# A change to a kernel

A Trainium2 kernel in raw Bass. Each change is traced through the code before it is run; then its result is given, and at the end why.

## The inputs

From the reference program:

~~~python
kernel_name = 'mk_decoder_postln_d1_seqx_r8_951b7f'
~~~

The reference program's inputs, by name, type and shape:

~~~text
x: float32 [32, 64, 256]
ctx_512: float32 [32, 64, 64]
L0_attn_Wq: float32 [256, 256]
L0_attn_Wk: float32 [256, 256]
L0_attn_Wv: float32 [256, 256]
L0_attn_Wg: float32 [256, 256]
L0_attn_Wp: float32 [256, 256]
L0_xattn_Wq: float32 [2048, 256]
L0_xattn_w_kc_q: float32 [16, 128, 192]
L0_xattn_w_kc_kv: float32 [16, 128, 64]
L0_xattn_W_qr: float32 [16, 192, 64]
L0_xattn_W_kr: float32 [16, 64, 64]
L0_xattn_Wo: float32 [256, 2048]
L0_ffn_gate_weight: float32 [32, 256]
L0_ffn_gate_up_proj: float32 [32, 192, 256]
L0_ffn_down_proj: float32 [32, 256, 96]
L0_ffn_layer_alpha: float32 []
~~~

## The kernel

This version passes the check below. Parts that the changes do not touch are left out, as marked.

~~~python
from contextlib import ExitStack
import numpy as np
import concourse.bass as bass
from concourse import mybir
F32 = mybir.dt.float32
F32R = mybir.dt.float32r
I32 = mybir.dt.int32
ALU = mybir.AluOpType
ACT = mybir.ActivationFunctionType
AX = mybir.AxisListType.X
P = 128
D = 256
KC = D // P
SEQ = 64
TOKENS = 32 * SEQ
TILES = 4
BT = TILES * P
BLOCKS = TOKENS // BT
SEQS = BT // SEQ
PAIRS = 8
DC = 64
DQ = 192
HALF = DQ // 2
EXPERTS = 32
INTER = 96
TOPK = 8
TAU = 0.05
GROUP = 4
ROWS = GROUP * INTER // P
SHARE = INTER // ROWS
GROUPS = EXPERTS // GROUP
GW = GROUP * INTER
LN_EPS = 1e-5
RMS_EPS = float(np.finfo(np.float32).eps)
RSQRT_SEED = 1597463007.0
def build(nc, a, out, c_dram):
    ctx = ExitStack()
    sb = lambda stack, name, shape, dt=F32: stack.enter_context(nc.sbuf_tensor(name, shape, dt))
    sem = lambda name: ctx.enter_context(nc.semaphore(name))
# ... lines 40 to 86 left out
    flat = roped[:, :, :, :].rearrange("p a b n -> p (a b n)")
    at = flat[:, 0:2048].rearrange("p (k r s) -> p k r s", k=2, s=P)
    ct = flat[:, 2048:3072].rearrange("p (r s) -> p r s", s=P)
    raw_wq = lq[:, :, :].rearrange("p r n -> p (r n)").rearrange("p (h c) -> p h c", h=16)
    raw_kcq = flat[:, 0:3072].rearrange("p (h q) -> p h q", h=16)
    x2f = x2T_all[:, :, :].rearrange("p c n -> p (c n)")
    l_qr = x2f[:, 0:2048].rearrange("p (r k n) -> p r k n", r=PAIRS, k=4)
    r_kr = x2f[:, 2048:2560].rearrange("p (r n) -> p r n", r=PAIRS)
    raw_wo = x2f.rearrange("p (h n) -> p h n", h=16)
    raw_kv = prod[:, 0:2, :].rearrange("p a n -> p (a n)").rearrange("p (h d) -> p h d", h=16)
    raw_w = [w.rearrange("p (c n) -> p c n", n=D)
             for w in (prod[:, 2, :], prod[:, 3, :], roped[:, 1, 2, :], roped[:, 1, 3, :])]
    att.close()
    ffn = ExitStack()
    f_raw = sb(ffn, "f_raw", [P, 2, KC * 2 * GW + ROWS * D])
    f_hi = sb(ffn, "f_hi", [P, 2, KC * 2 * GW + ROWS * D], F32R)
    f_lo = sb(ffn, "f_lo", [P, 2, KC * 2 * GW + ROWS * D], F32R)
    cT = sb(ffn, "cT", [P, TOKENS])
    cb = sb(ffn, "cb", [P, 2, TOKENS])
    y_hi = sb(ffn, "y_hi", [P, KC, TOKENS], F32R)
    y_lo = sb(ffn, "y_lo", [P, KC, TOKENS], F32R)
    sg = sb(ffn, "sg", [P, 2, BT])
    su = sb(ffn, "su", [P, 2, BT])
    hc = sb(ffn, "hc", [P, 2, BT])
    h_hi = sb(ffn, "h_hi", [P, 3, BT], F32R)
    h_lo = sb(ffn, "h_lo", [P, 3, BT], F32R)
    res = sb(ffn, "res", [P, BLOCKS, TILES, D])
    fst = sb(ffn, "fst", [P, TILES, 6])
    fsm = sb(ffn, "fsm", [P, 24])
    fscale = sb(ffn, "fscale", [P, BLOCKS, 2, TILES])
    fmv = fsm[:, 0:8].rearrange("p (t c) -> p t c", c=2)
    fnt = fsm[:, 8:20].rearrange("p (k t) -> p k t", t=4)
    ffn.close()
    acc = x2T_all
    GU = KC * 2 * GW
    def gate_up(w, kc, gu, j):
        o = (kc * 2 + gu) * GW + j * P
        return w[:, o:o + P]
    def down(w, j, m):
        o = GU + j * D + m * P
        return w[:, o:o + P]
    ps = ctx.enter_context(nc.psum_tensor("ps", [P, 8, 512], F32))
    bank = lambda i: ps[:, i, :]
    KV_BANKS = (3, 5)
    LOGITS = ps[:, 5, 0:TILES * EXPERTS]
    m_bank = lambda g, h: 4 + (g + h) % 2
    q_bank = lambda p, h: (6 if p < PAIRS - 1 else 2, 7)[h]
    LAST_LOGITS = ps[:, 4, 0:TILES * EXPERTS]
    s_ident, s_tables = sem("ident_loaded"), sem("tables_loaded")
    s_raw0 = [sem(f"raw_w{c}_loaded") for c in "qkvg"]
    s_const, s_raw1, s_raw2, s_raw3 = map(sem, ("const_loaded", "raw_a_loaded", "raw_m_loaded", "raw_u_loaded"))
    s_whi, s_wlo = sem("w_hi_ready"), sem("w_lo_ready")
    s_zero = sem("zeros_ready")
    s_aps, s_ahi, s_alo = sem("a_in_psum"), sem("a_hi_ready"), sem("a_lo_ready")
    s_mps, s_m = sem("m_in_psum"), sem("m_ready")
    s_ups, s_u = sem("u_in_psum"), sem("u_ready")
    s_xb, s_xbfree = sem("x_loaded"), sem("x_buffer_free")
    s_kv, s_kvfree = sem("kv_loaded"), sem("kv_buffer_free")
    s_ss = sem("square_sums_ready")
# ... lines 146 to 168 left out
    s_own_v, s_kprod = sem("vector_own_steps"), sem("kv_products_ready")
# ... lines 170 to 177 left out
    s_hhi, s_hlo = sem("hidden_hi_ready"), sem("hidden_lo_ready")
    s_d, s_acc = sem("down_step_done"), sem("accumulated")
    s_res_end = sem("last_tiles_ready")
    s_ft, s_scale, s_res, s_out = sem("ffn_out_in_psum"), sem("final_scale_ready"), sem("result_ready"), sem("result_stored")
    class Own:
        def __init__(self, eng, s):
            self.eng, self.s, self.n = eng, s, 0
        def step(self, ins):
            ins.then_inc(self.s, 1)
            self.n += 1
            return self.n
        def need(self, n=None):
            self.eng.wait_ge(self.s, self.n if n is None else n)
        def restart(self):
            self.need()
            self.eng.sem_clear(self.s)
            self.n = 0
    def split_matmuls(pe, dst, l_hi, l_lo, r_hi, r_lo, first, last, check=False):
        pe.matmul(dst, l_hi, r_hi, start=first, stop=False, skip_group_check=check)
        pe.matmul(dst, l_hi, r_lo, start=False, stop=False, skip_group_check=check)
        return pe.matmul(dst, l_lo, r_hi, start=False, stop=last, skip_group_check=check)
    def rsqrt(dve, own, value, y, t, half=None):
        own.need()
        own.step(dve.tensor_scalar(y.bitcast(I32), value.bitcast(I32), -0.5, RSQRT_SEED, ALU.mult, ALU.add))
        for _ in range(3):
            own.need()
            if half is not None:
                own.step(dve.scalar_tensor_tensor(out=t, in0=y, scalar=half, in1=y, op0=ALU.mult, op1=ALU.mult))
            else:
                own.step(dve.tensor_tensor(t, y, y, ALU.mult))
                own.need()
                own.step(dve.scalar_tensor_tensor(out=t, in0=t, scalar=-0.5, in1=value, op0=ALU.mult, op1=ALU.mult))
            own.need()
            own.step(dve.scalar_tensor_tensor(out=y, in0=t, scalar=1.5, in1=y, op0=ALU.add, op1=ALU.mult))
    STEPS = 2 * BLOCKS * ROWS
    NB = 2 * BLOCKS
    def place(k):
        return k // (BLOCKS * ROWS) % 2, k // ROWS % BLOCKS, k % ROWS
    cols = lambda n: slice(n * BT, (n + 1) * BT)
    def over_groups(eng, body):
        body(0, True, False)
        with eng.Fori(0, GROUPS // 2 - 2) as i:
            body(i + 1, False, False)
        body(GROUPS // 2 - 1, False, True)
    C_BANKS = (6, 7, 5, 4)
    def turn_c(pe, n):
        if n == LAST:
            pe.wait_ge(s_c, BLOCKS)
        else:
            pe.wait_ge(s_kept, 32 * LAST + 1)
        for t in range(TILES):
            src = rt[:, 3, t, :] if n == LAST else c_all[:, TILES * n + t, :]
            mm = pe.transpose(ps[0:EXPERTS, C_BANKS[n], t * P:(t + 1) * P], src, ident[:])
        mm.then_inc(s_ctp, 1)
    def cT_out(act, n):
        act.wait_ge(s_q, 24 * BLOCKS)
        act.wait_ge(s_ctp, n + 1)
        act.activation(cT[0:EXPERTS, cols(n)], ps[0:EXPERTS, C_BANKS[n], :], ACT.Copy).then_inc(s_cT, 1)
    def y_hi_out(act, n):
        src = x2T[:] if n == LAST else x2T_all[:, :, cols(n)]
        if n == LAST:
            act.wait_ge(s_x2T, 4 * BLOCKS)
        else:
            act.wait_ge(s_q, 24 * BLOCKS)
            act.wait_ge(s_kept, 32 * LAST + 1)
        act.activation(y_hi[:, :, cols(n)], src, ACT.Copy).then_inc(s_yhi, 1)
    def y_lo_out(pool, n):
        src = x2T[:] if n == LAST else x2T_all[:, :, cols(n)]
        pool.wait_ge(s_yhi, n + 1)
        pool.tensor_tensor(y_lo[:, :, cols(n)], src, y_hi[:, :, cols(n)].bitcast(F32), ALU.subtract).then_inc(s_ylo, 1)
    def f_hi_out(act, w, part):
        s = slice(part * 768, (part + 1) * 768)
        act.activation(f_hi[:, w, s], f_raw[:, w, s], ACT.Copy).then_inc(s_fhi, 1)
    def f_lo_out(pool, w, g):
        pool.wait_ge(s_fhi, g * 3 + 3)
        pool.tensor_tensor(f_lo[:, w], f_raw[:, w], f_hi[:, w].bitcast(F32), ALU.subtract).then_inc(s_flo, 1)
    F_PARTS = 6
    F_LO_STEPS = (5, 15)
    def f_lo_part(dve, w, g, part):
        dve.wait_ge(s_fhi, g * 3 + part // 2 + 1)
        s = slice(part * 384, (part + 1) * 384)
        ins = dve.tensor_tensor(f_lo[:, w, s], f_raw[:, w, s], f_hi[:, w, s].bitcast(F32), ALU.subtract)
        if part == F_PARTS - 1:
            ins.then_inc(s_flo, 1)
    def h_lo_out(eng, done, k, used=True):
        eng.wait_ge(s_hhi, done + 1)
        if used:
            eng.wait_ge(s_d, done - 2)
        if eng is nc.gpsimd and k == POOL_STEP:
            eng.wait_ge(s_hlo, done)
        eng.tensor_tensor(h_lo[:, k % 3], hc[:, k % 2], h_hi[:, k % 3].bitcast(F32), ALU.subtract).then_inc(s_hlo, 1)
    TURN_C = 7
    X2_STEP, LOGITS_STEP, ROUTE_STEPS = 0, 1, (1, 2, 3, 4, 5, 6)
    FINAL_BANKS = (4, 4, 0, 2)
    POOL_STEP = 17
    FINAL_STEP = 18
    def final_sum(n):
        f = FINAL_BANKS[n]
        return ps[:, f:f + 2, :].rearrange("p k (t d) -> p (k t) d", d=D)
    def ffn_scalar(act, x2T_out):
        def body(it, first, last):
            base = it * STEPS
            def hi(k):
                act.wait_ge(s_hc, base + k + 1)
                if not first or k >= 3:
                    act.wait_ge(s_d, base + k - 2)
                act.activation(h_hi[:, k % 3], hc[:, k % 2], ACT.Copy).then_inc(s_hhi, 1)
            for k in range(STEPS):
                act.wait_ge(s_g, base + k + 1)
                if not first or k >= 2:
                    act.wait_ge(s_su, base + k - 1)
                act.activation(sg[:, k % 2], bank(2 * (k % 2)), ACT.Silu).then_inc(s_sg, 1)
                if not first or k >= 1:
                    hi(k - 1)
                if first and k == X2_STEP:
                    x2T_out(LAST, 2, 7)
                    x2T_out(LAST, 3, 5)
                if first and k == LOGITS_STEP:
                    act.wait_ge(s_lsub, BLOCKS)
                    act.activation(rt[:, 1], rt[:, 0], ACT.Exp).then_inc(s_lexp, 1)
                if first and k == 3:
                    y_hi_out(act, LAST)
                if first and k == TURN_C:
                    cT_out(act, LAST)
                if 4 <= k < 7:
                    if k == 4:
                        act.wait_ge(s_fload[1], it * 32 + 32)
                    f_hi_out(act, 1, k - 4)
                if 14 <= k < 17 and not last:
                    if k == 14:
                        act.wait_ge(s_fload[0], it * 32 + 64)
                        act.wait_ge(s_d, base + STEPS // 2)
                    f_hi_out(act, 0, k - 14)
                if last and k == FINAL_STEP + 3:
                    final_apply(0)
            if last:
                hi(STEPS - 1)
                final_apply(1)
                final_apply(2)
                final_apply(3)
        def final_apply(n):
            y = final_sum(n)
            act.wait_ge(s_scale, n + 1)
            for t in range(2 if n == LAST else TILES):
                act.activation(res[:, n, t], y[:, t], ACT.Identity, bias=fscale[:, n, 1, t:t + 1],
                               scale=fscale[:, n, 0, t:t + 1]).then_inc(s_res, 1)
        over_groups(act, body)
    def ffn_pool(pool):
        y_lo_out(pool, LAST)
        for k in range(POOL_STEP, STEPS):
            h_lo_out(pool, (GROUPS // 2 - 1) * STEPS + k, k)
    def ffn_sync(sp, keep_x2):
        def load(w, g):
            sp.dma_start(f_raw[:, w, 0:GU], a["L0_ffn_gate_up_proj"][g]).then_inc(s_fload[w], 16)
            sp.dma_start(f_raw[:, w, GU:], a["L0_ffn_down_proj"][g]).then_inc(s_fload[w], 16)
        def load_c(w, g, n):
            rows = c_dram[g, :, cols(n)].unsqueeze(1).broadcast_to((GROUP, SHARE, BT))
            sp.dma_start(cb[:, w, cols(n)], rows).then_inc(s_cb[w][n], 16)
        def store_c(n):
            sp.wait_ge(s_cT, n + 1)
            sp.dma_start(c_dram.rearrange("g e t -> (g e) t")[:, cols(n)], cT[0:EXPERTS, cols(n)]).then_inc(s_cdram, 16)
            sp.wait_ge(s_cdram, 16 * n + 16)
            load_c(0, 0, n)
            load_c(1, 1, n)
        sp.wait_ge(s_qr, PAIRS * BLOCKS)
        sp.wait_ge(s_q, 24 * BLOCKS)
        sp.wait_ge(s_kept, 32 * LAST + 1)
        load(0, 0)
        load(1, 1)
        for n in range(LAST):
            store_c(n)
        keep_x2(LAST)
        store_c(LAST)
        with sp.Fori(0, GROUPS // 2 - 1) as it:
            for w in range(2):
                sp.wait_ge(s_flo, 2 * it + w + 1)
                load(w, 2 * it + w + 2)
            for w in range(2):
                for n in range(BLOCKS):
                    sp.wait_ge(s_hc, it * STEPS + w * (STEPS // 2) + ROWS * (n + 1))
                    load_c(w, 2 * it + w + 2, n)
        for n in range(BLOCKS):
            sp.wait_ge(s_res, TILES * (n + 1) - 2 * (n == LAST))
            if n == LAST:
                sp.wait_ge(s_res_end, 2)
            sp.dma_start(out[n], res[:, n]).then_inc(s_out, 16)
        sp.wait_ge(s_out, 16 * BLOCKS)
    def ffn_vector(dve, own, shift_logits, route):
        dve.sem_inc(s_acc, 1)
        def final_norm(n, part):
            y = final_sum(n)
            own.need()
            if part == 0:
                dve.wait_ge(s_ft, n + 1)
                for t in range(TILES):
                    own.step(dve.bn_stats(fst[:, t, :], y[:, t]))
            else:
                for t in range(TILES):
                    own.step(dve.bn_aggr(fmv[:, t, :], fst[:, t, :]))
                own.need()
                own.step(dve.tensor_scalar(fnt[:, 0], fmv[:, :, 1], LN_EPS, None, ALU.add))
                rsqrt(dve, own, fnt[:, 0], fscale[:, n, 0], fnt[:, 2])
                own.need()
                dve.scalar_tensor_tensor(out=fscale[:, n, 1], in0=fmv[:, :, 0], scalar=-1.0, in1=fscale[:, n, 0],
                                         op0=ALU.mult, op1=ALU.mult).then_inc(s_scale, 1)
                dve.wait_ge(s_scale, n + 1)
        def body(it, first, last):
            base = it * STEPS
            def lo(k):
                h_lo_out(dve, base + k, k, not first or k >= 3)
            def accumulate(nb):
                n = nb % BLOCKS
                if first and nb == LAST:
                    dve.wait_ge(s_kept, 32 * LAST + 17)
                dve.wait_ge(s_d, base + ROWS * (nb + 1))
                dve.wait_ge(s_acc, it * NB + nb + 1)
                dve.tensor_tensor(acc[:, :, cols(n)], acc[:, :, cols(n)], ps[:, 6:8, :], ALU.add).then_inc(s_acc, 1)
            for k in range(STEPS):
                if (k - 5) % ROWS == 0 and (not first or k >= 5):
                    accumulate((k - 5) // ROWS)
                w, n, j = place(k)
                dve.wait_ge(s_sg, base + k + 1)
                dve.wait_ge(s_up, base + k + 1)
                dve.tensor_tensor(su[:, k % 2], sg[:, k % 2], bank(2 * (k % 2) + 1), ALU.mult).then_inc(s_su, 1)
                if j == 0:
                    dve.wait_ge(s_cb[w][n], it * 16 + 16)
                if last and k >= POOL_STEP + 2:
                    dve.wait_ge(s_hlo, base + k - 1)
                dve.wait_ge(s_su, base + k + 1)
                dve.tensor_tensor(hc[:, k % 2], su[:, k % 2], cb[:, w, cols(n)], ALU.mult).then_inc(s_hc, 1)
                if (not first or k >= 1) and not (last and k > POOL_STEP):
                    lo(k - 1)
                if 0 <= k - F_LO_STEPS[0] < F_PARTS:
                    f_lo_part(dve, 1, 2 * it + 1, k - F_LO_STEPS[0])
                if 0 <= k - F_LO_STEPS[1] < F_PARTS and not last:
                    f_lo_part(dve, 0, 2 * it + 2, k - F_LO_STEPS[1])
                if first and k == LOGITS_STEP:
                    shift_logits(LAST, LAST_LOGITS)
                if first and k in ROUTE_STEPS:
                    route(LAST, ROUTE_STEPS.index(k))
                if last and k in (FINAL_STEP + 1, FINAL_STEP + 2):
                    final_norm(0, k - FINAL_STEP - 1)
                if last and k == FINAL_STEP + 4:
                    final_norm(1, 0)
            if last:
                final_norm(1, 1)
                final_norm(2, 0)
                accumulate(NB - 1)
                final_norm(2, 1)
                final_norm(3, 0)
                final_norm(3, 1)
                y = final_sum(LAST)
                for t in (2, 3):
                    dve.tensor_scalar(res[:, LAST, t], y[:, t], fmv[:, t, 0:1], fscale[:, LAST, 0, t:t + 1],
                                      ALU.subtract, ALU.mult).then_inc(s_res_end, 1)
        over_groups(dve, body)
    def ffn_tensor(pe, turn_x2, logits):
        def body(it, first, last):
            base = it * STEPS
            def up(k):
                w, n, j = place(k)
                f = 2 * (k % 2)
                if k % (STEPS // 2) == 0:
                    pe.wait_ge(s_fhi, 3 * (2 * it + w) + 3)
                    pe.wait_ge(s_flo, 2 * it + w + 1)
                if first and j == 0 and k < BLOCKS * ROWS:
                    pe.wait_ge(s_ylo, n + 1)
                if first and k == 0:
                    pe.wait_ge(s_sub, 8 * BLOCKS)
                if first and k == 1:
                    pe.wait_ge(s_at, 4 * BLOCKS)
                if not first or k >= 2:
                    pe.wait_ge(s_su, base + k - 1)
                for gu, s in ((0, s_g), (1, s_up)):
                    for kc in range(KC):
                        mm = split_matmuls(pe, bank(f + gu), gate_up(f_hi[:, w], kc, gu, j), gate_up(f_lo[:, w], kc, gu, j),
                                           y_hi[:, kc, cols(n)], y_lo[:, kc, cols(n)], kc == 0, kc == KC - 1)
                    mm.then_inc(s, 1)
            def dn(k):
                w, n, j = place(k)
                pe.wait_ge(s_hlo, base + k + 1)
                if first and k == 0:
                    pe.wait_ge(s_r2, 4 * BLOCKS)
                    pe.wait_ge(s_x2T, 4 * BLOCKS)
                if j == 0:
                    pe.wait_ge(s_acc, it * NB + k // ROWS + 1)
                for m in range(KC):
                    mm = split_matmuls(pe, bank(6 + m), down(f_hi[:, w], j, m), down(f_lo[:, w], j, m),
                                       h_hi[:, k % 3], h_lo[:, k % 3], j == 0, j == ROWS - 1)
                mm.then_inc(s_d, 1)
            def turn_out(n):
                pe.wait_ge(s_acc, GROUPS * BLOCKS - BLOCKS + n + 2)
                if n == 1:
                    pe.wait_ge(s_res, TILES)
                if n >= 2:
                    pe.wait_ge(s_su, GROUPS * BLOCKS * ROWS + n - LAST)
                f = FINAL_BANKS[n]
                for t in range(TILES):
                    for m in range(KC):
                        c = n * BT + t * P
                        mm = pe.transpose(ps[:, f + t // 2, (t % 2) * D + m * P:(t % 2) * D + (m + 1) * P],
                                          acc[:, m, c:c + P], ident[:])
                mm.then_inc(s_ft, 1)
            for k in range(STEPS):
                up(k)
                if not first or k >= 2:
                    dn(k - 2)
                if first and k == X2_STEP:
                    pe.wait_ge(s_x2T, 4 * BLOCKS - 2)
                    turn_x2(LAST, 2, 7)
                    pe.wait_ge(s_ct, 8 * BLOCKS)
                    turn_x2(LAST, 3, 5)
                if first and k == LOGITS_STEP:
                    logits(LAST, LAST_LOGITS)
                if first and k == TURN_C:
                    turn_c(pe, LAST)
                if last and k == FINAL_STEP:
                    turn_out(0)
                if last and k == FINAL_STEP + 3:
                    turn_out(1)
            if last:
                dn(STEPS - 2)
                turn_out(2)
                dn(STEPS - 1)
                turn_out(3)
        over_groups(pe, body)
    block = ctx.enter_context(nc.Block())
    LAST = BLOCKS - 1
    def over_blocks(linear, pairs, cross):
        linear(0)
        pairs(0, False, True)
        for b in range(LAST):
            cross(b, True)
            pairs(b + 1, True, b + 1 < LAST)
        cross(LAST, False)
    @block.sync
    def _(sp):
        def load_x(b):
            sp.dma_start(xb[:], a["x"][b]).then_inc(s_xb, 16)
        def load_kv(b):
            for h in range(2):
                sp.dma_start(kv[64 * h:64 * h + 64, :, :], a["ctx_512"][b]).then_inc(s_kv, 16)
        load_x(0)
        sp.dma_start(ident[:], a["ident"]).then_inc(s_ident, 16)
        for i, name in enumerate(("L0_attn_Wq", "L0_attn_Wk", "L0_attn_Wv", "L0_attn_Wg")):
            sp.dma_start(raw_w[i], a[name]).then_inc(s_raw0[i], 16)
        sp.dma_start(x2f[:, 0:2048], a["L0_xattn_W_qr"]).then_inc(s_raw2, 16)
# ... lines 525 to 537 left out
        def keep_x2(b):
            sp.wait_ge(s_x2T, 4 * b + 4)
            sp.dma_start(x2T_all[:, :, bass.ts(b, BT)], x2T[:]).then_inc(s_kept, 16)
        def keep_c(b):
            sp.wait_ge(s_c, b + 1)
            sp.dma_start(c_all[:, bass.ts(b, TILES), :], rt[:, 3, :, :]).then_inc(s_kept, 16)
        def next_kv(b):
            sp.wait_ge(s_bd, 2 * b + 2)
            load_kv(b + 1)
        def next_x(b):
            sp.wait_ge(s_r1, 2 * b + 2)
            load_x(b + 1)
# ... lines 550 to 558 left out
    def _(pool):
# ... lines 560 to 563 left out
        def rope_kv(b):
            pool.wait_ge(s_kv, 32 * b + 32)
            for lo, src in ((0, 32), (32, 0)):
                sink = ropek[:, 1, lo:lo + 32].unsqueeze(1).broadcast_to((P, SEQS, 32))
                pool.tensor_tensor(kt[:, :, lo:lo + 32], kv[:, :, src:src + 32], sink, ALU.mult).then_inc(s_kprod, 1)
            pool.wait_ge(s_kprod, 3 * b + 2)
            pool.tensor_tensor(kv[:], kv[:], cosk, ALU.mult).then_inc(s_kprod, 1)
        def diagonal(b):
            pool.wait_ge(s_kprod, 3 * b + 3)
            for h in range(2):
                r = slice(64 * h, 64 * h + 64)
                if h:
                    pool.wait_ge(s_bd, 2 * b + 1)
                pool.tensor_tensor(bd[r, :, 64 * h:64 * h + 64], kv[r], kt[r], ALU.add).then_inc(s_bd, 1)
            pool.wait_ge(s_bd, 2 * b + 2)
        def linear(b):
            rope_kv(b)
            diagonal(b)
        def pairs(b, later, following):
            if later:
                pool.wait_ge(s_uo, 4 * b)
            for p in range(PAIRS):
                for k in range(2):
                    pool.wait_ge(s_rp, 24 * b + 3 * p + k + 1)
                    if p >= 2 and k == 0:
                        pool.wait_ge(s_qr, 8 * b + p - 1)
                    pool.tensor_tensor(roped[:, p % 2, k], prod[:, 2 * k], prod[:, 2 * k + 1], ALU.add)\
                        .then_inc(s_rope, 1)
        def cross(b, following):
            if following:
                rope_kv(b + 1)
                pool.wait_ge(s_seqfree, b + 1)
                diagonal(b + 1)
            else:
                for n in range(LAST):
                    y_lo_out(pool, n)
                    if n == 0:
                        f_lo_out(pool, 0, 0)
# ... lines 602 to 604 left out
    def _(act):
        def squares(b):
            act.wait_ge(s_xb, 16 * b + 16)
            for t in range(TILES):
                act.activation(xn[:, t], xb[:, t], ACT.Square, accum_out=ss[:, t:t + 1]).then_inc(s_ss, 1)
        def xT_hi_out(b, m, s_in, s_done):
            act.wait_ge(s_in, 2 * b + m + 1)
            act.activation(xT_hi[:, m], bank((6, 7)[m]), ACT.Copy).then_inc(s_done, 1)
        def tanh(b, i):
            act.wait_ge(s_pj, 8 * b + i + 1)
            act.activation(qkgv[:, (0, 1, 2, 3, 6, 7, 4, 5)[i]], bank(6 + i % 2), ACT.Tanh, scale=0.5).then_inc(s_th, 1)
        def x2T_out(b, t, f):
            act.wait_ge(s_x2t, 4 * b + t + 1)
            if t == 0:
                act.wait_ge(s_kept, 32 * b + 1)
            act.activation(x2T[:, :, t * P:(t + 1) * P],
                           ps[:, f, 0:KC * P].rearrange("p (c s) -> p c s", c=KC), ACT.Copy).then_inc(s_x2T, 1)
        def bdT_out(b, i):
            act.wait_ge(s_bdt, 2 * b + i + 1)
            act.activation(bdT[:, 4 * i:4 * i + 4, :].rearrange("p s n -> p (s n)"), bank(KV_BANKS[i]), ACT.Copy)\
                .then_inc(s_bdT, 1)
        def a_hi_out(k):
            p, kc = k // KC, k % KC
            act.wait_ge(s_aps, k + 1)
            act.activation(a_hi[:, kc, p, :], ps[:, k % 4, 0:384], ACT.Copy).then_inc(s_ahi, 1)
        def linear(b):
            squares(b)
            def w_hi_out(i):
                act.wait_ge(s_raw0[i], 16)
                act.activation(w_hi[:, i], raw_w[i], ACT.Copy).then_inc(s_whi, 1)
# ... lines 635 to 663 left out
        def pairs(b, later, following):
            act.wait_ge(s_x1, 4 * b + 4)
            if later:
                x2T_out(b - 1, 2, 5)
            else:
                act.activation(x1[:], xn[:], ACT.Copy).then_inc(s_x1c, 1)
            for p in range(PAIRS):
                act.wait_ge(s_qr, 8 * b + p + 1)
                if p < PAIRS - 1:
                    act.activation(lq[:, p].rearrange("p (h n) -> p h n", h=2), ps[:, 6:8, 0:256], ACT.Copy)\
                        .then_inc(s_lq, 1)
                else:
                    act.activation(lq[:, p, 0:256], ps[:, q_bank(p, 0), 0:256], ACT.Copy)
                    act.activation(lq[:, p, 256:512], ps[:, q_bank(p, 1), 0:256], ACT.Copy).then_inc(s_lq, 1)
# ... lines 678 to 686 left out
        def cross(b, following):
            n = b + 1
            def expo(t):
                for i in range(2):
                    w = e[:, t % 2, i * 512:(i + 1) * 512]
                    act.wait_ge(s_sub, 8 * b + 2 * t + i + 1)
                    act.activation(w, w, ACT.Exp).then_inc(s_exp, 1)
            def turned(t):
                act.wait_ge(s_tp, 4 * b + t + 1)
                act.activation(at[:, t % 2], ps[:, 2:4, :].rearrange("p k (r s) -> p (k r) s", s=P), ACT.Copy)\
                    .then_inc(s_at, 1)
            def context(t):
                for h in range(2):
                    act.wait_ge(s_av, 8 * b + 2 * t + h + 1)
                    act.activation(ct[:, :, 64 * h:64 * h + 64], bank(4 + h).rearrange("p (r s) -> p r s", s=SEQ),
                                   ACT.Copy).then_inc(s_ct, 1)
            xout = lambda t: x2T_out(b, t, 5 if following else 7)
            if following:
                xT_hi_out(n, 0, s_xt, s_xthi)
# ... lines 706 to 731 left out
                bdT_out(n, 1)
            else:
                for m in range(LAST):
                    cT_out(act, m)
# ... lines 736 to 759 left out
    def _(dve):
        own = Own(dve, s_own_v)
        bc = lambda x, n: x.unsqueeze(2).broadcast_to((P, x.shape[1], n))
        def norm_rows(src, t0, n, s_done):
            for t in range(t0, t0 + n):
                own.step(dve.bn_stats(stats[:, t, :], src[:, t]))
            own.need()
            for t in range(t0, t0 + n):
                own.step(dve.bn_aggr(mv[:, t, :], stats[:, t, :]))
            own.need()
            val, y, w = (nt[:, k, t0:t0 + n] for k in range(3))
            own.step(dve.tensor_scalar(val, mv[:, t0:t0 + n, 1], LN_EPS, None, ALU.add))
            if n == 1:
                own.step(dve.tensor_scalar(half, mv[:, t0:t0 + n, 1], LN_EPS, -0.5, ALU.add, ALU.mult))
            rsqrt(dve, own, val, y, w, half if n == 1 else None)
            own.need()
            for t in range(t0, t0 + n):
                dve.tensor_scalar(src[:, t], src[:, t], mv[:, t, 0:1], nt[:, 1, t:t + 1], ALU.subtract, ALU.mult)\
                    .then_inc(s_done, 1)
        def rms(b):
            dve.wait_ge(s_ss, 4 * b + 4)
            own.need()
            own.step(dve.tensor_scalar(nt[:, 0], ss, 1.0 / D, RMS_EPS, ALU.mult, ALU.add))
            rsqrt(dve, own, nt[:, 0], nt[:, 1], nt[:, 2])
            own.need()
            for t in range(TILES):
                dve.tensor_scalar(xn[:, t], xb[:, t], nt[:, 1, t:t + 1], None, ALU.mult).then_inc(s_xn, 1)
        def xT_lo_out(b, m, s_in, s_done):
            dve.wait_ge(s_in, 2 * b + m + 1)
            dve.tensor_tensor(xT_lo[:, m], bank(6 + m), xT_hi[:, m].bitcast(F32), ALU.subtract).then_inc(s_done, 1)
        def silu(b, i):
            dve.wait_ge(s_th, 8 * b + i + 1)
            dst = qkgv[:, (0, 1, 2, 3, 6, 7)[i]]
            dve.scalar_tensor_tensor(out=dst, in0=dst, scalar=1.0, in1=bank(6 + i % 2), op0=ALU.add, op1=ALU.mult)\
                .then_inc(s_pa, 1)
        def masked(b):
            dve.wait_ge(s_st, b + 1)
            dve.tensor_tensor(st[:].rearrange("p (t n) -> p t n", n=P), bank(6).rearrange("p (t n) -> p t n", n=P),
                              mask[:].unsqueeze(1).broadcast_to((P, TILES, P)), ALU.mult).then_inc(s_sm, 1)
        def gated(b, m):
            dve.wait_ge(s_ot, 2 * b + m + 1)
            dve.scalar_tensor_tensor(out=gT[:, m], in0=gT[:, m], scalar=1.0, in1=bank((7, 6)[m]),
                                     op0=ALU.add, op1=ALU.mult).then_inc(s_og, 1)
        def residual1(b, i):
            dve.wait_ge(s_y, 2 * b + i + 1)
            dve.scalar_tensor_tensor(
                out=xn[:, 2 * i:2 * i + 2], in0=bank(7 - i).rearrange("p (t n) -> p t n", n=D), scalar=1.0 / 16,
                in1=xb[:, 2 * i:2 * i + 2], op0=ALU.mult, op1=ALU.add).then_inc(s_r1, 1)
        def norm1(b):
            dve.wait_ge(s_r1, 2 * b + 2)
            own.need()
            norm_rows(xn, 0, TILES, s_x1)
        def a_lo_out(k):
            p, kc = k // KC, k % KC
            dve.wait_ge(s_ahi, k + 1)
            dve.tensor_tensor(a_lo[:, kc, p, :], ps[:, k % 4, 0:384], a_hi[:, kc, p, :].bitcast(F32), ALU.subtract)\
                .then_inc(s_alo, 1)
        def linear(b):
            rms(b)
            def w_lo_out(i):
                dve.wait_ge(s_whi, i + 1)
                dve.tensor_tensor(w_lo[:, i], raw_w[i], w_hi[:, i].bitcast(F32), ALU.subtract).then_inc(s_wlo, 1)
            w_lo_out(0)
            xT_lo_out(b, 0, s_xthi, s_xtlo)
# ... lines 824 to 843 left out
            dve.wait_ge(s_tables, 4 * 16)
            own.step(dve.tensor_scalar(neg, alpha[:], 0.0, None, ALU.is_lt))
            own.restart()
        t64 = lambda ap: ap.rearrange("p (s n) -> p s n", n=SEQ)
        def times(dst, src, table):
            return dve.tensor_tensor(
                t64(dst), t64(bank(src)), ropeq[:, table, :].unsqueeze(1).broadcast_to((P, SEQS, SEQ)), ALU.mult)
        def pairs(b, later, following):
            own.need()
            for p in range(PAIRS):
# ... lines 854 to 856 left out
                for k in range(3):
                    if k < 2:
# ... lines 859 to 862 left out
                        times(prod[:, 2 * k + 1], f + 1 - k, 2 * k + 1).then_inc(s_rp, 1)
                    else:
                        if p >= 2:
                            dve.wait_ge(s_qr, 8 * b + p - 1)
# ... lines 867 to 878 left out
        def shift(b, t):
# ... lines 880 to 883 left out
            for i in range(2):
# ... lines 885 to 889 left out
                own.need()
                dve.tensor_tensor(heads(e[:, t % 2, i * 512:(i + 1) * 512]), sc, bc(m, SEQ), ALU.subtract)\
                    .then_inc(s_sub, 1)
        def normalise(b, t, halves=(0, 1)):
            for i in halves:
                dve.wait_ge(s_exp, 8 * b + 2 * t + i + 1)
                w = heads(e[:, t % 2, i * 512:(i + 1) * 512])
                own.need()
                own.step(dve.tensor_reduce(sm[:, 0, 8 * i:8 * i + 8], w, AX, ALU.add))
                own.need()
                own.step(dve.reciprocal(sm[:, 1, 8 * i:8 * i + 8], sm[:, 0, 8 * i:8 * i + 8]))
                own.need()
                dve.tensor_tensor(w, w, bc(sm[:, 1, 8 * i:8 * i + 8], SEQ), ALU.mult).then_inc(s_nrm, 1)
        def residual2(b, t, f):
            dve.wait_ge(s_uo, 4 * b + t + 1)
            if t == 0:
                dve.wait_ge(s_x1c, b + 1)
            dve.tensor_tensor(x1[:, t], ps[:, f, 0:D], x1[:, t], ALU.add).then_inc(s_r2, 1)
        def norm2(b, t):
            dve.wait_ge(s_r2, 4 * b + t + 1)
            own.need()
            norm_rows(x1, t, 1, s_x2)
# ... lines 912 to 914 left out
        def tt(o, x, y, op):
            own.need()
            own.step(dve.tensor_tensor(o, x, y, op))
        def red(o, x, op):
            own.need()
            own.step(dve.tensor_reduce(o, x, AX, op))
        def shift_logits(b, place):
            lg = place.rearrange("p (t x) -> p t x", x=EXPERTS)
            dve.wait_ge(s_lg, b + 1)
            red(row(0), lg, ALU.max)
            own.need()
            dve.tensor_tensor(r0, lg, rb(0), ALU.subtract).then_inc(s_lsub, 1)
        def route(b, part):
            if part == 0:
                dve.wait_ge(s_lexp, b + 1)
                red(row(1), r1, ALU.add)
                own.need()
                own.step(dve.reciprocal(row(2), row(1)))
                tt(r0, r1, rb(2), ALU.mult)
            elif part == 1:
                own.need()
                for t in range(TILES):
                    own.step(dve.max(top[:, t, :], r0[:, t]))
                own.need()
                for t in range(TILES):
                    own.step(dve.match_replace(r1[:, t], top[:, t, :], r0[:, t], -1.0))
                own.need()
                own.step(dve.scalar_tensor_tensor(out=r2, in0=r1, scalar=0.0, in1=r0, op0=ALU.is_lt, op1=ALU.mult))
            elif part == 2:
                red(row(0), r2, ALU.add)
                own.step(dve.tensor_tensor(row(3), top[:, :, 7], neg.broadcast_to((P, TILES)), ALU.mult))
                own.step(dve.tensor_scalar(rs[:, 4, 0:1], neg, -1.0, 1.0, ALU.mult, ALU.add))
                own.need()
                own.step(dve.tensor_scalar(row(1), row(0), 1e-12, None, ALU.max))
                own.step(dve.scalar_tensor_tensor(out=row(3), in0=top[:, :, 0], scalar=rs[:, 4, 0:1], in1=row(3),
                                                  op0=ALU.mult, op1=ALU.add))
                own.need()
                own.step(dve.reciprocal(row(2), row(1)))
                own.step(dve.tensor_tensor(r1, r0, rb(3), ALU.is_equal))
                own.need()
                own.step(dve.tensor_tensor(r2, r2, rb(2), ALU.mult))
            elif part == 3:
                own.need()
                own.step(dve.tensor_tensor(r1, r1, rev_index[:].unsqueeze(1).broadcast_to((P, TILES, EXPERTS)),
                                           ALU.mult))
                red(row(5), r1, ALU.max)
                own.step(dve.tensor_scalar(r0, r2, alpha[:, 0:1], None, ALU.mult))
                tt(r1, r1, rb(5), ALU.is_equal)
                tt(r1, r1, r2, ALU.mult)
            elif part == 4:
                red(row(6), r0, ALU.max)
                own.need()
                own.step(dve.tensor_scalar(row(7), row(6), TAU, None, ALU.is_lt))
                own.step(dve.scalar_tensor_tensor(out=r2, in0=r0, scalar=TAU, in1=r2, op0=ALU.is_ge, op1=ALU.mult))
                tt(r1, r1, rb(7), ALU.mult)
                tt(r2, r2, r1, ALU.add)
            else:
                red(row(0), r2, ALU.add)
                own.need()
                own.step(dve.tensor_scalar(row(1), row(0), 1e-12, None, ALU.max))
                own.need()
                own.step(dve.reciprocal(row(2), row(1)))
                own.need()
                dve.wait_ge(s_kept, 32 * b + 1)
                dve.tensor_tensor(r3, r2, rb(2), ALU.mult).then_inc(s_c, 1)
        def cross(b, following):
            n = b + 1
            if following:
# ... lines 983 to 1013 left out
                norm2(b, 2)
            else:
                shift(b, 0)
                normalise(b, 0)
# ... lines 1018 to 1034 left out
    def _(pe):
        def turn_x(b, m, s_in, s_done):
            for t in range(TILES):
                pe.wait_ge(s_in, 4 * b + t + 1)
                mm = pe.transpose(ps[:, 6 + m, t * P:(t + 1) * P], xn[:, t, m * P:(m + 1) * P], ident[:])
            mm.then_inc(s_done, 1)
        def projection(b, i):
# ... lines 1042 to 1046 left out
            if w == 2:
                for t in (2 * m, 2 * m + 1):
                    s = slice(t * P, (t + 1) * P)
                    for kc in range(KC):
                        mm = split_matmuls(pe, ps[:, 6 + m, (t % 2) * D:(t % 2 + 1) * D], xT_hi[:, kc, s],
                                           xT_lo[:, kc, s], w_hi[:, w, kc, :], w_lo[:, w, kc, :],
                                           kc == 0, kc == KC - 1)
            else:
                s = slice(m * P, (m + 1) * P)
                for kc in range(KC):
                    mm = split_matmuls(pe, bank(6 + m), w_hi[:, w, kc, s], w_lo[:, w, kc, s], xT_hi[:, kc, :],
                                       xT_lo[:, kc, :], kc == 0, kc == KC - 1)
            mm.then_inc(s_pj, 1)
        def self_scores(b):
            pe.wait_ge(s_th, 8 * b + 7)
            for t in range(TILES):
                s = slice(t * P, (t + 1) * P)
                for kc in range(KC):
                    mm = pe.matmul(ps[:, 6, s], kT[:, kc, s], qT[:, kc, s], start=kc == 0, stop=kc == KC - 1)
            mm.then_inc(s_st, 1)
        def self_context(b, m):
            if m == 0:
                pe.wait_ge(s_th, 8 * b + 8)
                pe.wait_ge(s_pa, 6 * b + 6)
                pe.wait_ge(s_sm, b + 1)
            for t in range(TILES):
                s = slice(t * P, (t + 1) * P)
                mm = pe.matmul(ps[:, 7 - m, s], v[:, t, m * P:(m + 1) * P], st[:, s], start=True, stop=True)
            mm.then_inc(s_ot, 1)
        def attn_out(b, i):
            pe.wait_ge(s_og, 2 * b + 2)
            for t in (2 * i, 2 * i + 1):
                for kc in range(KC):
                    mm = pe.matmul(ps[:, 7 - i, (t % 2) * D:(t % 2 + 1) * D], gT[:, kc, t * P:(t + 1) * P],
                                   wp[:, kc, :], start=kc == 0, stop=kc == KC - 1)
            mm.then_inc(s_y, 1)
        def turn_kv(b, i, f):
            pe.wait_ge(s_bd, 2 * b + 2)
            for q in range(4 * i, 4 * i + 4):
                mm = pe.transpose(ps[:, f, (q % 4) * P:(q % 4 + 1) * P], bd[:, q, :], ident[:])
            mm.then_inc(s_bdt, 1)
# ... lines 1088 to 1113 left out
        def fold_u():
            pe.wait_ge(s_raw3, 32)
            pe.wait_ge(s_m, PAIRS)
            for i in range(PAIRS // 2):
                if i >= 2:
                    pe.wait_ge(s_u, i - 1)
                for c in (2 * i, 2 * i + 1):
                    for h in range(2):
                        head = 4 * (c % 4) + 2 * h + c // 4
                        mm = pe.matmul(ps[64 * h:64 * h + 64, 4 + i % 2, (c % 2) * D:(c % 2 + 1) * D],
                                       raw_kv[:, head, :], raw_wo[:, head, :], start=True, stop=True)
                mm.then_inc(s_ups, 1)
        def turn_x2(b, t, f):
            pe.wait_ge(s_x2, 4 * b + t + 1)
            for m in range(KC):
                mm = pe.transpose(ps[:, f, m * P:(m + 1) * P], x1[:, t, m * P:(m + 1) * P], ident[:])
            mm.then_inc(s_x2t, 1)
        def logits(b, place):
            pe.wait_ge(s_x2T, 4 * b + 4)
            for t in range(TILES):
                for kc in range(KC):
                    mm = pe.matmul(place[:, t * EXPERTS:(t + 1) * EXPERTS], x2T[:, kc, t * P:(t + 1) * P],
                                   gate_w[:, kc, :], start=kc == 0, stop=kc == KC - 1)
            mm.then_inc(s_lg, 1)
# ... lines 1138 to 1232 left out
            def turn(t):
                for p in range(PAIRS):
                    if p % 4 == 0:
                        pe.wait_ge(s_nrm, 8 * b + 2 * t + p // 4 + 1)
                    mm = pe.transpose(ps[:, 2 + p // 4, (p % 4) * P:(p % 4 + 1) * P], e[:, t % 2, p * P:(p + 1) * P],
                                      ident[:])
                mm.then_inc(s_tp, 1)
# ... lines 1240 to 1252 left out
            def project(t):
                f = 4 if following else 6
                pe.wait_ge(s_ct, 8 * b + 2 * t + 2)
                if not following and t >= 1:
                    pe.wait_ge(s_r2, 4 * b + t)
                for c in range(PAIRS):
                    mm = pe.matmul(ps[:, f, 0:D], ct[:, c, :], u_w[:, (c + 4 * (t // 2)) % 8, :],
                                   start=c == 0, stop=c == PAIRS - 1)
                mm.then_inc(s_uo, 1)
            def xout(t):
                if following:
                    pe.wait_ge(s_ct, 8 * b + 6)
                if t >= 1:
                    pe.wait_ge(s_x2T, 4 * b + t)
                turn_x2(b, t, 5 if following else 7)
# ... lines 1268 to 1338 left out
def _constants():
# ... lines 1340 to 1343 left out
    def table(dim):
        inv = (f(1.0) / np.power(f(10000.0), np.arange(0, dim, 2, dtype=f) / f(dim))).astype(f)
        ang = np.repeat(np.arange(SEQ, dtype=f)[:, None] * inv[None, :], 2, axis=1)
        return np.sin(ang).astype(f), np.cos(ang).astype(f)
# ... lines 1348 to 1352 left out
    c["ropeq"] = np.ascontiguousarray(np.tile(rows.transpose(2, 0, 1), (2, 1, 1))).astype(f)
    sin, cos = table(DC)
    sin = np.concatenate([-sin[:, :32], sin[:, 32:]], 1)
    c["ropek"] = np.ascontiguousarray(np.tile(np.stack([cos, sin], axis=1), (2, 1, 1))).astype(f)
    c["rev_index"] = np.tile(np.arange(EXPERTS, 0, -1, dtype=f)[None], (P, 1))
    return c
def kernel(**inputs):
# ... lines 1360 to 1384 left out
    aps = {n: nc.dram_tensor("in_" + n, v.shape, mybir.dt.from_np(v.dtype), kind="ExternalInput").ap()
           for n, v in arrays.items()}
    out = nc.dram_tensor("out", (BLOCKS, P, TILES, D), F32, kind="ExternalOutput").ap()
    c_dram = nc.dram_tensor("routing", (GROUPS, GROUP, TOKENS), F32).ap()
# ... lines 1389 to 1392 left out
~~~

## The check

Each version is built for the chip and then run in the instruction-level simulator with its race detector on. The run must end, and the outputs must be finite and agree with the reference within bounds. A version can fail by a data race, a semaphore race, a deadlock, NaN or inf, wrong values, a read of memory that it has not written, or a refusal by the build. The simulator fills memory that was never written with NaN and refuses most reads of bytes that still belong to an earlier tile.

## Change 1, to the kernel above

~~~diff
--- before.py
+++ after.py
@@ -111,11 +111,10 @@
     h_hi = sb(ffn, "h_hi", [P, 3, BT], F32R)
     h_lo = sb(ffn, "h_lo", [P, 3, BT], F32R)
     res = sb(ffn, "res", [P, BLOCKS, TILES, D])
-    fst = sb(ffn, "fst", [P, TILES, 6])
-    fsm = sb(ffn, "fsm", [P, 24])
-    fscale = sb(ffn, "fscale", [P, BLOCKS, 2, TILES])
-    fmv = fsm[:, 0:8].rearrange("p (t c) -> p t c", c=2)
-    fnt = fsm[:, 8:20].rearrange("p (k t) -> p k t", t=4)
+    fst = sb(ffn, "fst", [P, BLOCKS * TILES, 6])
+    fmv = sb(ffn, "fmv", [P, BLOCKS * TILES, 2])
+    fnt = sb(ffn, "fnt", [P, 2, BLOCKS * TILES])
+    fscale = sb(ffn, "fscale", [P, 2, BLOCKS * TILES])
     ffn.close()
     acc = x2T_all
     GU = KC * 2 * GW
@@ -270,7 +269,7 @@
     X2_STEP, LOGITS_STEP, ROUTE_STEPS = 0, 1, (1, 2, 3, 4, 5, 6)
     FINAL_BANKS = (4, 4, 0, 2)
     POOL_STEP = 17
-    FINAL_STEP = 18
+    TURN_OUT_STEPS, STATS_STEPS, SCALE_STEPS, APPLY_STEPS = (17, 20), (18, 21), (19, 22), (20, 23)
     def final_sum(n):
         f = FINAL_BANKS[n]
         return ps[:, f:f + 2, :].rearrange("p k (t d) -> p (k t) d", d=D)
@@ -283,6 +282,8 @@
                     act.wait_ge(s_d, base + k - 2)
                 act.activation(h_hi[:, k % 3], hc[:, k % 2], ACT.Copy).then_inc(s_hhi, 1)
             for k in range(STEPS):
+                if last and k in APPLY_STEPS:
+                    final_apply(APPLY_STEPS.index(k))
                 act.wait_ge(s_g, base + k + 1)
                 if not first or k >= 2:
                     act.wait_ge(s_su, base + k - 1)
@@ -308,19 +309,17 @@
                         act.wait_ge(s_fload[0], it * 32 + 64)
                         act.wait_ge(s_d, base + STEPS // 2)
                     f_hi_out(act, 0, k - 14)
-                if last and k == FINAL_STEP + 3:
-                    final_apply(0)
             if last:
                 hi(STEPS - 1)
-                final_apply(1)
                 final_apply(2)
                 final_apply(3)
         def final_apply(n):
             y = final_sum(n)
-            act.wait_ge(s_scale, n + 1)
-            for t in range(2 if n == LAST else TILES):
-                act.activation(res[:, n, t], y[:, t], ACT.Identity, bias=fscale[:, n, 1, t:t + 1],
-                               scale=fscale[:, n, 0, t:t + 1]).then_inc(s_res, 1)
+            act.wait_ge(s_scale, min(n, LAST - 1) + 1)
+            for t in range(0 if n < LAST - 1 else 2, TILES):
+                i = TILES * n + t
+                act.activation(res[:, n, t], y[:, t], ACT.Identity, bias=fscale[:, 1, i:i + 1],
+                               scale=fscale[:, 0, i:i + 1]).then_inc(s_res, 1)
         over_groups(act, body)
     def ffn_pool(pool):
         y_lo_out(pool, LAST)
@@ -356,31 +355,35 @@
                 for n in range(BLOCKS):
                     sp.wait_ge(s_hc, it * STEPS + w * (STEPS // 2) + ROWS * (n + 1))
                     load_c(w, 2 * it + w + 2, n)
-        for n in range(BLOCKS):
-            sp.wait_ge(s_res, TILES * (n + 1) - 2 * (n == LAST))
-            if n == LAST:
-                sp.wait_ge(s_res_end, 2)
+        for n in range(LAST - 1):
+            sp.wait_ge(s_res, TILES * (n + 1))
             sp.dma_start(out[n], res[:, n]).then_inc(s_out, 16)
-        sp.wait_ge(s_out, 16 * BLOCKS)
+        for n in (LAST - 1, LAST):
+            sp.wait_ge(s_res_end, 2 * (n - LAST + 2))
+            sp.dma_start(out[n, :, 0:2], res[:, n, 0:2]).then_inc(s_out, 16)
+            sp.wait_ge(s_res, TILES * (LAST - 1) + 2 * (n - LAST + 2))
+            sp.dma_start(out[n, :, 2:4], res[:, n, 2:4]).then_inc(s_out, 16)
+        sp.wait_ge(s_out, 16 * (BLOCKS + 2))
     def ffn_vector(dve, own, shift_logits, route):
         dve.sem_inc(s_acc, 1)
-        def final_norm(n, part):
+        def final_stats(n):
             y = final_sum(n)
             own.need()
-            if part == 0:
-                dve.wait_ge(s_ft, n + 1)
-                for t in range(TILES):
-                    own.step(dve.bn_stats(fst[:, t, :], y[:, t]))
-            else:
-                for t in range(TILES):
-                    own.step(dve.bn_aggr(fmv[:, t, :], fst[:, t, :]))
-                own.need()
-                own.step(dve.tensor_scalar(fnt[:, 0], fmv[:, :, 1], LN_EPS, None, ALU.add))
-                rsqrt(dve, own, fnt[:, 0], fscale[:, n, 0], fnt[:, 2])
-                own.need()
-                dve.scalar_tensor_tensor(out=fscale[:, n, 1], in0=fmv[:, :, 0], scalar=-1.0, in1=fscale[:, n, 0],
-                                         op0=ALU.mult, op1=ALU.mult).then_inc(s_scale, 1)
-                dve.wait_ge(s_scale, n + 1)
+            for t in range(TILES):
+                dve.wait_ge(s_ft, n + 1 + (t // 2 if n == LAST else 0))
+                own.step(dve.bn_stats(fst[:, TILES * n + t, :], y[:, t]))
+        def final_scale(n, blocks):
+            i = slice(TILES * n, TILES * (n + blocks))
+            own.need()
+            for t in range(i.start, i.stop):
+                own.step(dve.bn_aggr(fmv[:, t, :], fst[:, t, :]))
+            own.need()
+            own.step(dve.tensor_scalar(fnt[:, 0, i], fmv[:, i, 1], LN_EPS, None, ALU.add))
+            rsqrt(dve, own, fnt[:, 0, i], fscale[:, 0, i], fnt[:, 1, i])
+            own.need()
+            dve.scalar_tensor_tensor(out=fscale[:, 1, i], in0=fmv[:, i, 0], scalar=-1.0, in1=fscale[:, 0, i],
+                                     op0=ALU.mult, op1=ALU.mult).then_inc(s_scale, 1)
+            dve.wait_ge(s_scale, n + 1)
         def body(it, first, last):
             base = it * STEPS
             def lo(k):
@@ -391,7 +394,9 @@
                     dve.wait_ge(s_kept, 32 * LAST + 17)
                 dve.wait_ge(s_d, base + ROWS * (nb + 1))
                 dve.wait_ge(s_acc, it * NB + nb + 1)
-                dve.tensor_tensor(acc[:, :, cols(n)], acc[:, :, cols(n)], ps[:, 6:8, :], ALU.add).then_inc(s_acc, 1)
+                for m in (slice(0, KC),) if nb < NB - 1 or not last else (slice(0, 1), slice(1, 2)):
+                    dve.tensor_tensor(acc[:, m, cols(n)], acc[:, m, cols(n)], ps[:, 6 + m.start:6 + m.stop, :], ALU.add)\
+                        .then_inc(s_acc, 1)
             for k in range(STEPS):
                 if (k - 5) % ROWS == 0 and (not first or k >= 5):
                     accumulate((k - 5) // ROWS)
@@ -415,21 +420,21 @@
                     shift_logits(LAST, LAST_LOGITS)
                 if first and k in ROUTE_STEPS:
                     route(LAST, ROUTE_STEPS.index(k))
-                if last and k in (FINAL_STEP + 1, FINAL_STEP + 2):
-                    final_norm(0, k - FINAL_STEP - 1)
-                if last and k == FINAL_STEP + 4:
-                    final_norm(1, 0)
+                if last and k in STATS_STEPS:
+                    final_stats(STATS_STEPS.index(k))
+                if last and k in SCALE_STEPS:
+                    final_scale(SCALE_STEPS.index(k), 1)
             if last:
-                final_norm(1, 1)
-                final_norm(2, 0)
+                final_stats(LAST - 1)
                 accumulate(NB - 1)
-                final_norm(2, 1)
-                final_norm(3, 0)
-                final_norm(3, 1)
-                y = final_sum(LAST)
-                for t in (2, 3):
-                    dve.tensor_scalar(res[:, LAST, t], y[:, t], fmv[:, t, 0:1], fscale[:, LAST, 0, t:t + 1],
-                                      ALU.subtract, ALU.mult).then_inc(s_res_end, 1)
+                final_stats(LAST)
+                final_scale(LAST - 1, 2)
+                for n in (LAST - 1, LAST):
+                    y = final_sum(n)
+                    for t in (0, 1):
+                        i = TILES * n + t
+                        dve.tensor_scalar(res[:, n, t], y[:, t], fmv[:, i, 0:1], fscale[:, 0, i:i + 1],
+                                          ALU.subtract, ALU.mult).then_inc(s_res_end, 1)
         over_groups(dve, body)
     def ffn_tensor(pe, turn_x2, logits):
         def body(it, first, last):
@@ -472,12 +477,15 @@
                 if n >= 2:
                     pe.wait_ge(s_su, GROUPS * BLOCKS * ROWS + n - LAST)
                 f = FINAL_BANKS[n]
-                for t in range(TILES):
-                    for m in range(KC):
+                for m in range(KC):
+                    if n == LAST and m == 1:
+                        pe.wait_ge(s_acc, GROUPS * BLOCKS + 2)
+                    for t in range(TILES):
                         c = n * BT + t * P
                         mm = pe.transpose(ps[:, f + t // 2, (t % 2) * D + m * P:(t % 2) * D + (m + 1) * P],
                                           acc[:, m, c:c + P], ident[:])
-                mm.then_inc(s_ft, 1)
+                        if m == KC - 1 and (t == TILES - 1 or n == LAST and t == 1):
+                            mm.then_inc(s_ft, 1)
             for k in range(STEPS):
                 up(k)
                 if not first or k >= 2:
@@ -491,10 +499,8 @@
                     logits(LAST, LAST_LOGITS)
                 if first and k == TURN_C:
                     turn_c(pe, LAST)
-                if last and k == FINAL_STEP:
-                    turn_out(0)
-                if last and k == FINAL_STEP + 3:
-                    turn_out(1)
+                if last and k in TURN_OUT_STEPS:
+                    turn_out(TURN_OUT_STEPS.index(k))
             if last:
                 dn(STEPS - 2)
                 turn_out(2)
~~~

### Trace

1. The hunks in order.
   - Buffers: `fst` becomes [P,16,6], `fmv` [P,16,2], `fnt` [P,2,16], `fscale` [P,2,16]; `fsm` goes.
   - Step tables: turn-outs at 17, 20; stats at 18, 21; scales at 19, 22; applies at 20, 23. `FINAL_STEP` goes.
   - Scalar: `final_apply(0)` and `(1)` move to the start of steps 20 and 23. Blocks 2 and 3 cover only t = 2, 3; the `s_scale` wait is capped at 3.
   - Sync: two whole stores, four half stores, `s_out` to 96.
   - Vector: `final_stats` and `final_scale` replace `final_norm`; the last `accumulate` is split by m; the direct `res` writes cover t = 0, 1 of blocks 2 and 3.
   - Tensor: `turn_out` loops m outside t, has an extra `s_acc` wait and a second `s_ft` increment for block 3.

2. Constants: BLOCKS 4, ROWS 3, STEPS 24, NB 8, GROUPS 8, LAST 3. The bodies are it = 0, two loop trips (1, 2), and it = 3 with base 72. Every changed action except the accumulate loop's form is under `last`, so no Python-side `own.n` count enters the dynamic loop.

3. Buffers. Old bytes per partition are 96 + 96 + 128 = 320; new are 384 + 128 + 128 + 128 = 768. Growth is 448 bytes. The persistent total depends on lines 40 to 86, left out, so no sum can be formed. First accesses: `bn_stats` writes `fst` row 4n+t, `bn_aggr` reads the same row and writes `fmv`, `tensor_scalar` writes `fnt[:, 0, i]`, rsqrt writes `fscale[:, 0, i]` and then `fnt[:, 1, i]`, and the last op writes `fscale[:, 1, i]`. Each row is written before it is read, under the same index.

4. `s_acc` starts at 1. In the last body accumulate(nb) brings it to 26 + nb, except nb = 7, which gives 33 and then 34. In the middle trips the tuple is `(slice(0, KC),)`, one instruction and one increment, so `it * NB + nb + 1` still holds: accumulate(0) at it = 1 waits for 9, which is 1 + 8. With nb = 7 and `last` the operands are `acc[:, 0:1, cols]` and `ps[:, 6:7, :]`, both [P,1,512], then 1:2 and 7:8. One PSUM input each, which VectorE allows. The halves are disjoint, so they need no wait between them.

5. turn_out(0), PE step 17: it waits for s_acc ≥ 30, accumulate(4), issued by Vector at the start of step 17 after s_d ≥ 87, that is dn(14) at PE step 16. dn(15) already needs that 30. Could Vector's new stats at step 18 block PE? They wait s_ft ≥ 1, and turn_out(0) stands before up(18), which Vector step 18 consumes anyway. No cycle.

6. Scalar step 20: `final_apply(0)` waits s_scale ≥ 1 before Silu(20). Vector gives it at the end of step 19, needing sg(19), up(19) and s_hlo ≥ 90. lo(17) is Pool's and needs hi(17), issued by Scalar at step 18. All precede Scalar's step 20. PE step 20: dn(18) needs s_hlo ≥ 91 (hi(18) at Scalar step 19) and s_acc ≥ 31 (accumulate(5), which needs s_d ≥ 90, dn(17) at PE step 19). turn_out(1) then waits s_res ≥ 4, supplied by final_apply(0), which depends on nothing from PE past up(19) and turn_out(0). The cycle does not exist.

7. Reuse of banks 4 and 5 by turn_out(1): the readers are bn_stats(0) and final_apply(0). s_res = 4 follows the activations; those follow s_scale = 1, which Vector issued after `own.need()` over its bn_stats. Both readers are ordered before the transposes.

8. Steps 21 to 23: stats(1) wait s_ft ≥ 2 from PE step 20, scale(1) at 22 gives s_scale 2, and Scalar step 23 applies it. Is hi(22), which now follows final_apply(1), needed earlier? Vector step 23 waits s_hlo ≥ 94, lo(21), whose hi(21) is in Scalar step 22. Vector step 22 needs only 93. Progress holds.

9. Tail on PE: dn(21) needs s_acc ≥ 32, accumulate(6) at Vector step 23. dn(22) needs lo(22), hence hi(22) in Scalar step 23. turn_out(2) waits s_acc ≥ 32 and s_su ≥ 95; su(22) was the last reader of banks 0 and 1, with Silu(22) ahead of it through s_sg. Vector's final_stats(2) waits s_ft ≥ 3, given by turn_out(2) without any later Vector action. Pool supplies lo(23) from Scalar's hi(23); then dn(23) brings s_d to 96 and accumulate(7) runs.

10. turn_out(3): s_acc ≥ 33 covers half m = 0, and `GROUPS * BLOCKS + 2` = 34 covers m = 1 before the first read of `acc[:, 1]`. s_su ≥ 96 frees banks 2 and 3. Could the m = 0 transposes collide with the second accumulate? They write banks 2 and 3; Vector reads bank 7. Different banks.

11. s_ft: blocks 0 to 2 increment at m = 1, t = 3 only (1, 2, 3). Block 3 increments at t = 1 (4) and t = 3 (5). Stats wait 4 for t = 0, 1 and 5 for t = 2, 3. At 4, are both column halves of bank 2 written? m = 0 for all t came earlier, and m = 1 for t = 0, 1 just finished; the Trainium skill's TensorE page states that matmuls complete in program order. PE then writes only bank 3 while Vector reads bank 2, so the PSUM page's collision rule is not met. Interleaving m across banks loses no data: that page says first_mm clears bits, not data, and a transpose accumulates nothing here.

12. final_scale(2, 2): i = 8:16, eight aggregations after an `own.need()` that covers all eight bn_stats. Each rsqrt step is preceded by a need. The bias op waits for rsqrt through own, raises s_scale to 3, and Vector waits 3. Scalar's waits are min(n, 2) + 1 = 1, 2, 3, 3, matching three increments. The shapes are all [P,8], `fmv[:, i, 0]` merely having step 2.

13. Concurrent last reads: Scalar reads block 2 t = 2, 3 (bank 1) and block 3 t = 2, 3 (bank 3). Vector reads block 2 t = 0, 1 (bank 0) and block 3 t = 0, 1 (bank 2). The sets never meet. The result slices are disjoint too. Vector's formula (y − mean)·rstd equals Scalar's scale·y + bias.

14. Stores: s_res runs 4, 8, 10, 12, and the waits are 4, 8, 10, 12. s_res_end runs to 4; the waits are 2 and 4, with Vector finishing block 2's pair first. `out[n, :, 0:2]` and `res[:, n, 0:2]` are both [P,2,256]. Six DMAs give 96, which is awaited in full. All 16 tiles are written and stored.

15. Nothing found leads to a failure. The riskiest access is the early bn_stats on bank 2 during turn_out(3), closed by `dve.wait_ge(s_ft, n + 1 + (t // 2 if n == LAST else 0))` against the increment at t = 1, m = 1. What stays unseen is the SBUF total, with 448 bytes added. The forecast is a pass.

Verdict before the run: it passes the check (chance of passing: 92 in 100).

### Result

The version passed the check. It also gave the right result on a Trainium2 chip.

## Why change 1 passed

A near version failed with a data race:

~~~text
PsumBankConflict: PSUM bank conflict (core 0): DVE READ(ps) and the earlier PE WRITE(ps) both use PSUM bank 2, partitions 0-31, and nothing orders them: the earlier instruction is PE instruction #4270 and engine DVE is only synchronized with PE instructions through #4269.
Prior Instruction I-9010 :  PE Matmult out=[dt.float32@ps_set+1408:[[4096, 128], [1, 128]]] in=[dt.float32@ident_set:[[128, 128], [1, 128]], dt.float32@x2T_all_set+3712:[[4096, 128], [1, 128]]] start_tensor_calc=True stop_tensor_calc=True is_transpose=True tile_size=(128, 128) tile_position=(0, 0)  update:S[ffn_out_in_psum]++1
[cut]
~~~

From that version to this one:

~~~diff
--- before.py
+++ after.py
@@ -371,5 +371,5 @@
             own.need()
             for t in range(TILES):
-                dve.wait_ge(s_ft, n + 1 + (t if n == LAST else 0))
+                dve.wait_ge(s_ft, n + 1 + (t // 2 if n == LAST else 0))
                 own.step(dve.bn_stats(fst[:, TILES * n + t, :], y[:, t]))
         def final_scale(n, blocks):
@@ -485,5 +485,5 @@
                         mm = pe.transpose(ps[:, f + t // 2, (t % 2) * D + m * P:(t % 2) * D + (m + 1) * P],
                                           acc[:, m, c:c + P], ident[:])
-                        if m == KC - 1 and (n == LAST or t == TILES - 1):
+                        if m == KC - 1 and (t == TILES - 1 or n == LAST and t == 1):
                             mm.then_inc(s_ft, 1)
             for k in range(STEPS):
~~~

The weakest place is the last block, where Vector's `bn_stats` starts while `turn_out(3)` is still writing PSUM. `FINAL_BANKS` gives block 3 banks 2 and 3: t = 0, 1 share bank 2 and t = 2, 3 share bank 3. The passing code raises `s_ft` at m = 1 only for t = 1 and t = 3, and Vector waits `n + 1 + (t // 2 if n == LAST else 0)`, so 4 for t = 0, 1 and 5 for t = 2, 3. At 4 both column halves of bank 2 are written and PE writes only bank 3.

The near version raised `s_ft` for every t and waited `t` more. Its `bn_stats` of t = 0 could read bank 2 once transpose #4269 was done, while #4270 had nothing ordering it. The printed write is that transpose: `ps_set+1408` is 1024 + 384, bank 2 with t = 1, m = 1; `x2T_all_set+3712` is 2048 + 1536 + 128, the same t and m in block 3. The two columns are disjoint, but the message judges by bank. The PSUM page gives the same rule for the chip: two engines in one bank × quadrant collide even at disjoint columns. The near version on a chip: not run.

The trace in hindsight. Step 11 decided it: at count 4 it asks whether bank 2 is complete and finds PE left with bank 3 only; step 15 names that access as the riskiest. Step 2 is false in "Every changed action except the accumulate loop's form is under `last`": the changed stores in `ffn_sync` have no `last`; they stand after `sp.Fori` and run once. The conclusion about `own.n` is unaffected. The recounted sizes and semaphore values in steps 3 to 14 agree with the code. Step 3 left the SBUF total open because lines are left out; the pass shows that the added 448 bytes fit.

To carry over. When a wait is loosened so that Vector starts on PSUM while TensorE is still writing, check that each semaphore count is reached only after the last write into the whole bank that Vector reads, not just into its columns.
